# Two causal attention layers, each followed by a routed expert feed-forward layer

A Trainium2 kernel in raw Bass, and a series of changes to it. Each change is traced through the code, then its result is given.

The kernel normalizes 1024 tokens, runs an attention layer and a routed expert layer, and then a second pair of the same kind. Each engine has its own program, and PE, ACT, DVE and Pool walk one list of attention steps per layer that `put` places by unit and step. PSUM banks are shared out by `Ring`: a plan order gives each use a bank, PE counts `full`, and the emptying engine counts `free`. `exp_scores` puts the causal mask into a bank by a matmul and adds the scores less their row maximum; ACT takes the exponent into one of six `pT` tiles, and PE's `value` multiplies them with the values and sums them. Semaphores order the engines, and in many places also instructions of one engine.

## The inputs

The reference program's inputs, by name, type and shape:

~~~text
L0_attn_x: float32 [4, 256, 256]
L0_attn_Wq: float32 [256, 512]
L0_attn_Wk: float32 [256, 128]
L0_attn_Wv: float32 [256, 128]
L0_attn_Wo: float32 [512, 256]
L0_attn_lambda_q1: float32 [16]
L0_attn_lambda_k1: float32 [16]
L0_attn_lambda_q2: float32 [16]
L0_attn_lambda_k2: float32 [16]
L0_attn_gn_w: float32 [512]
L0_attn_gn_b: float32 [512]
L0_ffn_gate_w: float32 [16, 256]
L0_ffn_w1: float32 [16, 176, 256]
L0_ffn_w2: float32 [16, 256, 176]
L0_ffn_w3: float32 [16, 176, 256]
L0_ffn_sw1: float32 [352, 256]
L0_ffn_sw2: float32 [256, 352]
L0_ffn_sw3: float32 [352, 256]
L1_attn_Wqkv: float32 [768, 256]
L1_attn_bqkv: float32 [768]
L1_attn_Wo: float32 [256, 256]
L1_attn_bo: float32 [256]
L1_ffn_gate_weight: float32 [8, 256]
L1_ffn_w1: float32 [8, 256, 256]
L1_ffn_w2: float32 [8, 256, 256]
~~~

## The kernel

This version passes the check below. Parts that the changes do not touch are left out, as marked.

~~~python
from contextlib import ExitStack
import concourse.bass as bass
from concourse import mybir
import numpy as np
P = 128
ALU = mybir.AluOpType
ACT = mybir.ActivationFunctionType
F32 = mybir.dt.float32
I32 = mybir.dt.int32
U32 = mybir.dt.uint32
BF16 = mybir.dt.bfloat16
AX_X = mybir.AxisListType.X
BATCH, SEQ, D = 4, 256, 256
TILES = BATCH * SEQ // P
HALVES = SEQ // P
KD = D // P
DH = 16
EPS = 1e-5
LAMBDA_INIT = 0.2
MASKED = -1e30
PARTS = 3
STACK = 6 * DH
DEEP = STACK + PARTS
SCALE = DH ** -0.5
E0, SHARED, F0 = 16, 2, 176
EXPERTS0 = E0 + SHARED
FH = F0 // 2
TOP = 2
TOKENS = BATCH * SEQ
SLOT_TILES0 = (TOP * TOKENS + E0 * (P - 1)) // P
E1, F1 = 8, 256
CAPACITY = 160
SCHEDULE = (
    dict(project=((0, 1), (0, 2)), rotate=((0, 2), (0, 3)), split=(1, 1), stack=(1, 1),
         parts=((2, 1), (2, 2), (2, 3), (3, 1), (3, 2)), next_tile=4, rows=((3, 1), (8, 1)),
         recip=(1, 1), norm=((2, 2), (3, 2), (4, 2), (5, 2)), mean=(6, 1), variance=(6, 3), scale=(7, 2),
         out=((7, 3), (8, 1)), logits=(0, 3), choose=(1, 3), ranks=(3, 3),
         send=tuple((16 + i, 3) for i in range(8)), down=()),
    dict(project=((0, 1), (0, 2)), rotate=((0, 2), (0, 3)), split=(0, 3), stack=(0, 3),
         parts=((1, 1), (1, 2), (1, 2), (1, 3)), next_tile=2, rows=((1, 3), (4, 1)),
         recip=(1, 1), norm=((1, 2), (1, 3)), mean=None, variance=None, scale=None,
         out=((3, 2), (3, 3)), logits=(0, 3), choose=(1, 3), ranks=(3, 3),
         send=tuple((8 + i // 2, 3) for i in range(8)), down=(21, 21, 21, 22, 22, 22, 23, 23)),
)
SLOTS1 = E1 * CAPACITY
SLOT_TILES1 = SLOTS1 // P
QUAD = 32
QUADS = P // QUAD
UNITS_MAX = 8
ROPE_COLS = HALVES * 2 * DH
C_IDENT, C_ROPE = 0, P
C_IOTA = C_ROPE + 2 * ROPE_COLS
C_SLOT1 = C_IOTA + E0
C_SPARE = C_SLOT1 + E1
C_HEAD = C_SPARE + TILES
C_PICK = C_HEAD + P
C_ODD = C_PICK + (UNITS_MAX + 1) * QUAD
C_NEG1 = C_KEPT = C_ODD + 2
C_TRIU = C_NEG1 + P
C_FILLED = C_TABLES = C_TRIU + P
C_BEFORE = C_FILLED + TILES
C_TILE = C_BEFORE + E0 * E0
C_COLS = C_TILE + SLOT_TILES0
def constants():
    c = np.zeros((P, C_COLS), np.float32)
    r = np.arange(P)
    c[:, C_IDENT:C_IDENT + P] = np.eye(P)
    c[:, C_NEG1:C_NEG1 + P] = np.where(r[None, :] > r[:, None], MASKED, 0.0)
    c[:, C_TRIU:C_TRIU + P] = r[:, None] <= r[None, :]
# ... lines 70 to 94 left out
class Ring:
    def __init__(self, banks, full, **free):
        self.banks, self.full, self.free, self.order, self.at = banks, full, free, [], {}
    def plan(self, key, engine):
        ordinal = 1 + sum(e == engine for e, _ in self.order)
        self.at[key] = len(self.order)
        self.order.append((engine, ordinal))
    def bank(self, key):
        return self.banks[self.at[key] % len(self.banks)]
    def wait_free(self, pe, key):
        before = self.at[key] - len(self.banks)
        if before >= 0:
            engine, ordinal = self.order[before]
            pe.wait_ge(self.free[engine], ordinal)
    def wait_full(self, eng, key):
        eng.wait_ge(self.full, self.at[key] + 1)
    def emptied(self, key):
        engine, ordinal = self.order[self.at[key]]
        return self.free[engine], ordinal
    def wait_drained(self, pe, keys=None):
        for name, s in self.free.items():
            n = sum(self.order[at][0] == name for key, at in self.at.items() if keys is None or key in keys)
            if n:
                pe.wait_ge(s, n)
def program(nc, x_d, consts_d, wqkv0_d, wo0_d, lam_d, gn_d, gate0_d, w13_d, w2_d,
            wqkv1_d, bqkv_d, wo1_d, bo_d, gate1_d, f1a_d, f1b_d, out_d, x0_slots_d, y0_slots_d, x1_slots_d, y1_slots_d):
    with ExitStack() as ctx:
        def sb(name, shape, dt=F32):
            return ctx.enter_context(nc.sbuf_tensor(name, shape, dt))
        def sem(name):
            return ctx.enter_context(nc.semaphore(name))
        banks = [ctx.enter_context(nc.psum_tensor(f"bank{i}", [P, 512], F32)) for i in range(8)]
        class Arena:
            def __init__(self, name, words):
                self.t, self.words, self.at = sb(name, [P, words]), words, 0
# ... lines 130 to 141 left out
            def restart(self):
                self.at = 0
# ... lines 144 to 197 left out
        def qk_piece(words, groups):
            return words[:, 0:groups * SEQ // 2].bitcast(BF16).rearrange("p (g t) -> p g t", t=SEQ)
# ... lines 200 to 262 left out
        r8a, r8b = small[:, 96:104], small[:, 104:112]
        lam2, lamx, lam = small[:, 112:114], small[:, 114:116], small[:, 116:117]
        lam_rows = small[:, 117:118]
        gn_stats = small[:, 200:224].rearrange("p (c s) -> p c s", s=6)
        gn_mv = small[:, 224:232].rearrange("p (c s) -> p c s", s=2)
        gn_mean, gn_vin, gn_ve, gn_rs, gn_t = (small[:, 232 + 4 * k:236 + 4 * k] for k in range(5))
        gn_scale, gn_bias = small[:, 252:256], small[:, 92:96]
        minus_half = small[:, 88:92]
        def attention_state(n, maps, kgroups, vheads, vwidth, kof):
            a = Stage()
            a.n, a.maps, a.units, a.groups = n, maps, maps // 4, maps + kgroups
            a.vheads, a.vw, a.kof = vheads, vwidth, kof
            a.tgroups = a.groups // 8
            a.pairs = a.units // 2
            a.wide = 2 * SEQ if n == 0 else SEQ
            p = f"a{n}_"
            a.pj = Ring(banks[0:2], sem(p + "pj_full"), act=sem(p + "pj_free_act"), dve=sem(p + "pj_free_dve"))
            a.s = Ring(banks[2:4], sem(p + "s_full"), dve=sem(p + "s_free"))
            a.st = Ring(banks[4:6], sem(p + "st_full"), act=sem(p + "st_free"))
            a.po = Ring(banks[7:8], sem(p + "po_full"), act=sem(p + "po_free_act"))
            a.valued = sem(p + "valued")
            a.sums_free = sem(p + "sums_free")
            a.onorm = sem(p + "onorm")
            a.stacked = sem(p + "stacked")
            a.nmax = sem(p + "nmax")
            a.rows = [sem(p + "rows0"), sem(p + "rows1")]
            a.ones = sem(p + "ones")
            a.stat = sem(p + "stat")
            a.gpow, a.z = sem(p + "gpow"), sem(p + "z")
            a.scaled = sem(p + "scaled")
            a.ones_all = len(qkT[n]) + (len(padded1) if n else 0)
            a.split = sem(p + "split")
            u = a.units
            queries, keys = list(range(maps // 8)), list(range(maps // 8, a.tgroups))
            a.order = keys + queries
            c = SCHEDULE[n]
            slots = [[[], [], [], []] for _ in range((BATCH + 4) * u)]
            def put(at, step, base=0):
                slots[base + at[0]][at[1]].append(step)
            for b in range(BATCH):
                here = b * u
                for half in range(HALVES):
                    i, base = 2 * b + half, here + half * c["next_tile"]
                    for at, use in zip(c["project"], ("q", "kv")):
                        put(at, ("project", (i, use)), base)
                    for at, use in zip(c["rotate"], ("q", "kv")):
                        put(at, ("rotate", (i, use)), base)
                    if i == 0:
                        put(c["logits"], ("logits", n))
                    put(c["split"], ("split", i), base)
                    put(c["stack"], ("stack", i), base)
                    for at, g in zip(c["parts"], a.order):
                        put(at, ("part", (i, g)), base)
                    put(c["rows"][half], ("rows", i), here + u)
                    put(c["out"][half], ("out", i), here + 3 * u)
# ... lines 318 to 371 left out
        def rope_tables(a, half):
            at = C_ROPE + a.n * ROPE_COLS + half * 2 * DH
            return cst[:, at:at + DH], cst[:, at + DH:at + 2 * DH]
        def max_use(a, q):
            return (0, range(4 * q, 4 * q + 4)) if q < a.units else (1, range(2 * (q - a.units), 2 * (q - a.units) + 2))
        def beside_experts(a, n):
            at = n - 1
            return a.tail[at:at + 1] if at >= 0 else []
        def back_at(n, lag):
            return [t for t in range(TILES) if max(SLOT_TILES0 + 7 + t, SLOT_TILES0 + 4 + 2 * t) + lag == n]
        def hot_of(n):
            return ((sc0, E0), (sc1, E1))[n][0][:, 5, :].bitcast(BF16)[:, 0:TILES * (E0, E1)[n]]
        def values_of(a, b):
            kept = vals0[:, b] if a.n == 0 else padded1[b].rearrange("p (h n) -> p h n", h=HALVES)
            return kept.rearrange("p h (v w) -> p h v w", w=QUAD)
        def value_columns(a, b, keys, j, r):
            return values_of(a, b)[:, keys, j // 2 if a.n == 0 else 4 * j + r, :]
        def pick_of(a, j):
            at = C_PICK + QUAD * (UNITS_MAX if a.n == 1 and j == 0 else j)
            return cst[:, at:at + QUAD]
        sums = banks[6][:, 0:SEQ]
        def raw_of(a, p):
            return o_raw[:, p * a.wide:(p + 1) * a.wide]
        def bfv(bank):
            return bank[:, :].bitcast(BF16).rearrange("p (m t) -> p m t", t=P)
# ... lines 397 to 424 left out
        def _(sp):
# ... lines 426 to 447 left out
            def maximum_rows(a, tiles):
                for i in tiles:
                    b, half = divmod(i, HALVES)
                    sp.wait_ge(*a.pj.emptied(("rows", i)))
                    if b >= 3:
                        sp.wait_ge(a.st.full, a.st.at[(b - 3, a.units - 1, 2)] + 1)
                    for k in range(PARTS):
                        sp.dma_start(qkT[a.n][b % 3][STACK + k:STACK + k + 1, 0:a.maps, half * P:half * P + P],
                                     nT[k * a.maps:(k + 1) * a.maps, i % 2, :]).then_inc(a.rows[b % 2], 16)
            maximum_rows(attns[0], range(TILES))
            a0 = attns[0]
            a0.st.wait_full(sp, (2, a0.units - 1, 2))
            for e in range(late_w2, EXPERTS0, 5):
                sp.dma_start(w2[0:FH, e:e + 5], w2_d[:, e:e + 5]).then_inc(ld["w2"], 16)
            a0.st.wait_full(sp, (BATCH - 1, a0.units - 1, 2))
            sp.dma_start(x_again, x_d.rearrange("(t p) d -> p t d", p=P)).then_inc(ld["x2"], 16)
            sp.wait_ge(sent0, 16 * TOP * TILES)
            for n in range(SLOT_TILES0 + 5):
# ... lines 466 to 469 left out
                if n >= 5:
                    j = n - 5
                    sp.wait_ge(*m0.dn.emptied(j))
                    sp.dma_start(y0_slots_d[j * P:j * P + P, :], ys[:, j % 4, :]).then_inc(ys_stored[j % 4], 16)
            sp.wait_ge(*a0.pj.emptied(("o", TILES - 1)))
            sp.dma_start(wqkv[:, :, :], wqkv1_d).then_inc(ld["wqkv1"], 16)
            sp.dma_start(wo[:, 0:2, :], wo1_d).then_inc(ld["wo1"], 16)
# ... lines 477 to 485 left out
            for e in range(E1):
                for c, (at, n) in enumerate(DN1):
                    sp.wait_ge(*m1.dn.emptied((e, c)))
                    row = e * CAPACITY + at
                    sp.dma_start(y1_slots_d[row:row + n, :], ys1[0:n, e % 2, c, :]).then_inc(ys1_stored[e % 2], 16)
# ... lines 491 to 495 left out
        def _(pe):
            def layer_norm(q, xn_t):
                for g in range(TILES // 2):
                    q.tp.wait_free(pe, g)
                    bank = q.tp.bank(g)
                    for u in range(2):
                        i = 2 * g + u
                        pe.wait_ge(q.xn, i + 1)
                        for k in range(KD):
                            mm = nc.tensor.transpose(bank[:, (2 * u + k) * P:(2 * u + k + 1) * P],
                                                     xn_t[:, i, k * P:(k + 1) * P], ident)
                    mm.then_inc(q.tp.full, 1)
            def logits(a):
                pe.wait_ge(ld["gate"], 32)
                norms[a.n].tp.wait_drained(pe)
                key = ("logits", a.n)
                a.pj.wait_free(pe, key)
                experts, weights = ((E0, gate), (E1, gate1))[a.n]
                for i in range(TILES):
                    for k in range(KD):
                        mm = nc.tensor.matmul(a.pj.bank(key)[:, i * experts:(i + 1) * experts], xnT[:, k, i, :],
                                              weights[:, k, :], start=(k == 0), stop=(k == KD - 1))
                mm.then_inc(a.pj.full, 1)
            def project(a, i, use):
                cols = slice(0, 512) if use == "q" else slice(512, 768)
                key = (use, i)
                a.pj.wait_free(pe, key)
                for k in range(KD):
                    mm = nc.tensor.matmul(a.pj.bank(key)[:, 0:cols.stop - cols.start], xnT[:, k, i, :], wqkv[:, k, cols],
                                          start=(k == 0), stop=(k == KD - 1))
                mm.then_inc(a.pj.full, 1)
            def part(a, i, g):
                pe.wait_ge(a.stacked, i + 1)
                key = ("t", i, g)
                a.pj.wait_free(pe, key)
                for u in range(8):
                    mm = nc.tensor.transpose(bfv(a.pj.bank(key))[0:STACK, u, :],
                                             stack[:, 8 * g + u].rearrange("p s d -> p (s d)"), identb[:, :])
                mm.then_inc(a.pj.full, 1)
            def transposed(a, i, m):
                last = max(a.order.index(m // 8), max(a.order.index(g) for g in range(a.maps // 8, a.tgroups)))
                pe.wait_ge(*a.pj.emptied(("t", i, a.order[last])))
            def scores(a, b, q):
                half, ms = max_use(a, q)
# ... lines 540 to 542 left out
                    transposed(a, 2 * b, ms[-1])
                a.s.wait_free(pe, (b, q))
                bank = a.s.bank((b, q))
                n = P * (half + 1)
                view = bank[:, :].rearrange("p (m s) -> p m s", s=n)
                nc.tensor.matmul(view[:, :, half * P:half * P + P], identb[:, :],
                                 neg_ts[:, :].unsqueeze(1).to_broadcast([P, len(ms), P]),
                                 start=True, stop=False, skip_group_check=True)
                for u, m in enumerate(ms):
                    mm = nc.tensor.matmul(view[:, u, :], qk[0:STACK, m, half * P:half * P + P],
                                          qk[0:STACK, a.maps + a.kof(m), 0:n],
                                          start=False, stop=True, skip_group_check=True)
                    if m == ms[-1]:
                        mm.then_inc(a.s.full, 1)
            def exp_scores(a, b, j, u):
                qk = qkT[a.n][b % 3]
                if u == 0:
                    pe.wait_ge(a.rows[b % 2], 16 * PARTS * HALVES * (b // 2 + 1))
                    pe.wait_ge(a.ones, a.ones_all)
                key = (b, j, u)
                a.st.wait_free(pe, key)
                bank = a.st.bank(key)
                if u < 2:
                    keys, ms, t0, n = 0, (4 * j + 2 * u, 4 * j + 2 * u + 1), 0, SEQ
                else:
                    keys, ms, t0, n = 1, range(4 * j, 4 * j + 4), P, P
                view = bank[:, :].rearrange("p (m t) -> p m t", t=n)
                nc.tensor.matmul(view[:, :, 0:P], neg_ts[:, :], identb[:, :].unsqueeze(1).to_broadcast([P, len(ms), P]),
                                 start=True, stop=False, skip_group_check=True)
                if a.n == 0:
                    nc.tensor.matmul(view, qk[0:DEEP, a.maps + j, keys * P:keys * P + P],
                                     qk[0:DEEP, ms[0]:ms[-1] + 1, t0:t0 + n], start=False, stop=True,
                                     skip_group_check=True).then_inc(a.st.full, 1)
                    return
                for v, m in enumerate(ms):
                    mm = nc.tensor.matmul(view[:, v, :], qk[0:DEEP, a.maps + a.kof(m), keys * P:keys * P + P],
                                          qk[0:DEEP, m, t0:t0 + n], start=False, stop=True, skip_group_check=True)
                mm.then_inc(a.st.full, 1)
            def rows(a, i):
                pe.wait_ge(a.nmax, i + 1)
                key = ("rows", i)
                a.pj.wait_free(pe, key)
                n = PARTS * a.maps
                nc.tensor.transpose(bfv(a.pj.bank(key))[0:n, 0, :], nparts[:, i % 2, 0:n], identb[:, :])\
                    .then_inc(a.pj.full, 1)
            def value(a, b, j):
                p, c = divmod(j, 2)
                key = ("o", b, p)
                if c == 0:
                    a.po.wait_free(pe, key)
                if j == 0 and b >= 1:
                    pe.wait_ge(a.sums_free, b)
                pe.wait_ge(*a.st.emptied((b, j, 2)))
                probs = [pT[a.st.at[(b, j, u)] % 6] for u in range(3)]
                o0 = c * SEQ if a.n == 0 else 0
                first = a.n == 0 or c == 0
                for keys in range(2):
                    t0 = keys * P
                    moving = [probs[2][:, r * P:r * P + P] if keys else probs[r // 2][:, (r % 2) * SEQ:(r % 2) * SEQ + SEQ]
                              for r in range(QUADS)]
                    for r in range(QUADS):
                        q = QUAD * r
                        mm = nc.tensor.matmul(a.po.bank(key)[q:q + QUAD, o0 + t0:o0 + SEQ], value_columns(a, b, keys, j, r),
                                              moving[r], start=(first and keys == 0), stop=(keys == 1),
                                              tile_position=(0, q), skip_group_check=True)
                    if keys and c:
                        mm.then_inc(a.po.full, 1)
                    for r in range(QUADS):
                        q = QUAD * r
                        mm = nc.tensor.matmul(sums[q:q + QUAD, t0:SEQ], pick_of(a, j), moving[r],
                                              start=(j == 0 and keys == 0), stop=(j == a.units - 1 and keys == 1),
                                              tile_position=(0, q), skip_group_check=True)
                mm.then_inc(a.valued, 1)
            def head_statistic(a, kind, b):
                key = (kind, b)
                pe.wait_ge(a.stat, 2 * b + (1 if kind == "mean" else 2))
                a.pj.wait_free(pe, key)
                nc.tensor.matmul(a.pj.bank(key)[:, 0:4], head_mean, gn_mv[:, :, 0] if kind == "mean" else gn_vin,
                                 start=True, stop=True).then_inc(a.pj.full, 1)
            def out(a, i):
                b, half = divmod(i, HALVES)
                pe.wait_ge(*((a.z, b + 1) if a.n == 0 else (a.onorm, a.pairs * (b + 1))))
                pe.wait_ge(ld["wo" if a.n == 0 else "wo1"], 16)
                key = ("o", i)
                a.pj.wait_free(pe, key)
                for c in range(a.pairs):
                    mm = nc.tensor.matmul(a.pj.bank(key)[:, 0:D], zT[:, c, half * P:half * P + P], wo[:, c, :],
                                          start=(c == 0), stop=(c == a.pairs - 1))
                mm.then_inc(a.pj.full, 1)
            def ranks(a):
                q, experts, hot = norms[a.n], (E0, E1)[a.n], hot_of(a.n)
                pe.wait_ge(q.hot, 1)
                key = ("ranks", a.n)
                a.pj.wait_free(pe, key)
                for i in range(TILES + 1):
                    for j in range(min(i + 1, TILES)):
                        mm = nc.tensor.matmul(a.pj.bank(key)[:, i * experts:(i + 1) * experts],
                                              (triu if j == i else ones)[:, :], hot[:, j * experts:(j + 1) * experts],
                                              start=(j == 0), stop=(j == min(i, TILES - 1)))
                mm.then_inc(a.pj.full, 1)
            def down(e):
                for c, (at, n) in enumerate(DN1):
                    m1.dn.wait_free(pe, (e, c))
                    for f in range(2):
                        mm = nc.tensor.matmul(m1.dn.bank((e, c))[0:n, 0:D], gelT[:, e, f, at:at + n],
                                              f1b[:, e, f, :], start=(f == 0), stop=(f == 1))
                        if f == 1:
                            mm.then_inc(m1.dn.full, 1)
            def attention(a, steps):
                for kind, w in steps:
                    if kind == "project":
                        project(a, *w)
                    elif kind == "part":
                        part(a, *w)
                    elif kind == "max":
                        scores(a, *w)
                    elif kind == "exp":
                        exp_scores(a, *w)
                    elif kind == "rows":
                        rows(a, w)
                    elif kind == "down":
                        down(w)
                    elif kind == "value":
                        value(a, *w)
                    elif kind in ("mean", "variance"):
                        head_statistic(a, kind, w)
                    elif kind == "out":
                        out(a, w)
                    elif kind == "logits":
                        logits(a)
                    elif kind == "ranks":
                        ranks(a)
            def experts0():
                chosen = {}
                def turn_rows(n):
                    m0.xt.wait_free(pe, n)
                    pe.wait_ge(xs_loaded[n % 4], 16 * (n // 4 + 1))
                    for k in range(KD):
                        mm = nc.tensor.transpose(m0.xt.bank(n)[:, k * P:(k + 1) * P], xs[:, n % 4, k * P:(k + 1) * P], ident)
                    mm.then_inc(m0.xt.full, 1)
                def up(n):
                    m0.up.wait_free(pe, n)
                    if n < SLOT_TILES0:
                        e = pe.value_load(tile_expert[0:1, n:n + 1], min_val=0, max_val=E0 - 1)
                        chosen[n] = e
                        pe.wait_ge(*m0.xt.emptied(n))
                    for k in range(KD):
                        if n < SLOT_TILES0:
# ... lines 691 to 694 left out
                        mm = nc.tensor.matmul(m0.up.bank(n)[:, 0:2 * F0], x_t, w, start=(k == 0), stop=(k == KD - 1))
                    mm.then_inc(m0.up.full, 1)
                def turn_hidden(n):
                    pe.wait_ge(*m0.up.emptied(n))
                    m0.ht.wait_free(pe, n)
                    for f in range(2):
                        mm = nc.tensor.transpose(m0.ht.bank(n)[0:FH, f * P:(f + 1) * P],
                                                 hid[:, n % 2, f * FH:(f + 1) * FH], ident)
                    mm.then_inc(m0.ht.full, 1)
                def down(n):
                    pe.wait_ge(*m0.ht.emptied(n))
                    m0.dn.wait_free(pe, n)
                    if n == 0:
                        pe.wait_ge(attns[0].sums_free, BATCH)
                    for f in range(2):
# ... lines 710 to 713 left out
                        mm = nc.tensor.matmul(m0.dn.bank(n)[:, 0:D], hidT[0:FH, n % 2, f, :], w,
                                              start=(f == 0), stop=(f == 1))
                    mm.then_inc(m0.dn.full, 1)
                pe.wait_ge(ld["w13"], 16 * 6)
                pe.wait_ge(ld["w2"], 16 * 3)
# ... lines 719 to 767 left out
        def _(act):
            def copy(dst, src):
                return nc.scalar.activation(dst, src, ACT.Copy)
            def layer_norm(q):
                for g in range(TILES // 2):
                    q.tp.wait_full(act, g)
                    copy(xnT[:, :, 2 * g:2 * g + 2, :].rearrange("p k u t -> p u k t"),
                         q.tp.bank(g)[:, :].rearrange("p (u k t) -> p u k t", u=2, k=KD)).then_inc(q.tp.free["act"], 1)
            def attention(a, steps):
                for kind, w in steps:
                    if kind == "choose":
                        act.wait_ge(norms[a.n].expin, 1)
                        sc = (sc0, sc1)[a.n]
                        nc.scalar.activation(sc[:, 1, :], sc[:, 0, :], ACT.Exp).then_inc(norms[a.n].expd, 1)
                    elif kind == "part":
                        i, g = w
                        b, half = divmod(i, HALVES)
                        if b >= 3:
                            act.wait_ge(a.st.full, a.st.at[(b - 3, a.units - 1, 2)] + 1)
                        key = ("t", i, g)
                        a.pj.wait_full(act, key)
                        copy(qkT[a.n][b % 3][0:STACK, 8 * g:8 * g + 8, half * P:half * P + P],
                             bfv(a.pj.bank(key))[0:STACK, :, :]).then_inc(a.pj.free["act"], 1)
                    elif kind == "rows":
                        b = w // HALVES
                        if w >= 2:
                            for p in range(2):
                                done = [i for i in range(w - 1) if (i // HALVES) % 2 == p]
                                if done:
                                    act.wait_ge(a.rows[p], 16 * PARTS * len(done))
                        a.pj.wait_full(act, ("rows", w))
                        n = PARTS * a.maps
                        copy(nT[0:n, w % 2, :], bfv(a.pj.bank(("rows", w)))[0:n, 0, :]).then_inc(a.pj.free["act"], 1)
                    elif kind == "exp":
                        at = a.st.at[w]
                        if at >= 6:
                            act.wait_ge(a.valued, at // 3 - 1)
                        a.st.wait_full(act, w)
                        nc.scalar.activation(pT[at % 6], a.st.bank(w)[:, :], ACT.Exp, scale=SCALE)\
                            .then_inc(a.st.free["act"], 1)
                    elif kind == "value" and w[1] % 2:
                        b, p = w[0], w[1] // 2
                        key = ("o", b, p)
                        if b >= 1:
                            act.wait_ge(a.onorm, a.pairs * (b - 1) + p + 1)
                        a.po.wait_full(act, key)
                        copy(raw_of(a, p), a.po.bank(key)[:, 0:a.wide]).then_inc(a.po.free["act"], 1)
                        if p == a.pairs - 1:
                            if b >= 1:
                                act.wait_ge(a.onorm, a.pairs * b)
                            act.wait_ge(a.valued, a.units * (b + 1))
                            copy(inverse, sums).then_inc(a.sums_free, 1)
                    elif kind == "z":
                        act.wait_ge(a.scaled, w + 1)
                        for c in range(a.pairs):
                            last = nc.scalar.activation(zT[:, c, :], zT[:, c, :], ACT.Identity,
                                                        scale=gn_scale[:, c:c + 1], bias=gn_bias[:, c:c + 1])
                        last.then_inc(a.z, 1)
                    elif kind == "out" and a.n == 0:
                        a.pj.wait_full(act, ("o", w))
                        if w == 0:
                            act.wait_ge(sent0, 16 * TOP * TILES)
                        copy(xres[:, w, :], a.pj.bank(("o", w))[:, 0:D]).then_inc(a.pj.free["act"], 1)
# ... lines 831 to 834 left out
            def rows_turned(n):
                m0.xt.wait_full(act, n)
                if n >= 2:
                    m0.up.wait_full(act, n - 2)
                copy(xsT[:, n % 2, :, :], m0.xt.bank(n)[:, 0:KD * P].rearrange("p (k t) -> p k t", t=P))\
                    .then_inc(m0.xt.free["act"], 1)
            rows_turned(0)
            for n in range(N0 + 4):
# ... lines 843 to 850 left out
                if n < N0:
                    m0.up.wait_full(act, n)
                    if n >= 2:
                        act.wait_ge(*m0.up.emptied(n - 2))
                    nc.scalar.activation(silu_a[:, n % 2, :], m0.up.bank(n)[:, 0:F0], ACT.Silu).then_inc(m0.silu, 1)
                if n:
# ... lines 857 to 874 left out
                act.wait_ge(back1[i], 16)
                nc.scalar.activation(y_back1[:, i, :], y_back1[:, i, :], ACT.Silu, scale=weight1[:, i:i + 1])\
                    .then_inc(m1.g, 1)
            attention(attns[1], attns[1].tail)
        @block.gpsimd
        def _(pool):
            nc.gpsimd.memset(zeros, 0.0).then_inc(zeroed, 1)
            nc.gpsimd.memset(ones[:, :], 1.0).then_inc(s_ones, 1)
            nc.gpsimd.memset(minus_half, -0.5).then_inc(s_ones, 1)
            pool.wait_ge(s_ones, 2)
            zero_fill = pool.to_reg(0.0)
            def power(ready, n, done, count, dst, src, width):
                pool.wait_ge(ready, n)
                nc.gpsimd.tensor_tensor(dst, src, minus_half[:, 0:width], ALU.pow).then_inc(done, 1)
                pool.wait_ge(done, count)
            def ones_beside(a):
                if a.n == 1:
                    for kept in padded1:
                        nc.gpsimd.memset(kept, 0.0).then_inc(a.ones, 1)
                    pool.wait_ge(a.ones, len(padded1))
                for qk in qkT[a.n]:
                    nc.gpsimd.memset(qk[STACK:P, a.maps:a.groups, :], 1.0).then_inc(a.ones, 1)
                pool.wait_ge(a.ones, a.ones_all)
            def attention(a, steps):
                for kind, w in steps:
                    if kind == "variance":
                        power(*a.pj.emptied((kind, w)), a.gpow, w + 1, gn_rs, gn_ve, 4)
                    elif kind == "stack":
                        m, ng = a.maps, a.groups
                        pool.wait_ge(a.split, w + 1)
                        nc.gpsimd.tensor_copy(stack[:, 0:m, 1:3, :], stack[:, 0:m, 0:1, :].to_broadcast([P, m, 2, DH]))
                        nc.gpsimd.tensor_copy(stack[:, m:ng, 3, :], stack[:, m:ng, 0, :])
                        nc.gpsimd.tensor_copy(stack[:, m:ng, 5, :], stack[:, m:ng, 0, :])
                        nc.gpsimd.tensor_copy(stack[:, 0:m, 3, :], stack[:, 0:m, 4, :])
                        nc.gpsimd.tensor_copy(stack[:, m:ng, 1, :], stack[:, m:ng, 4, :])
                        nc.gpsimd.tensor_tensor(stack[:, 0:m, 5, :], rot_a[:, 0:m, :], stack[:, 0:m, 4, :], ALU.subtract)
                        nc.gpsimd.tensor_tensor(stack[:, m:ng, 2, :], rot_a[:, m:ng, :], stack[:, m:ng, 4, :], ALU.subtract)\
                            .then_inc(a.stacked, 1)
                        pool.wait_ge(a.stacked, w + 1)
                    elif kind == "send" and a.n == 0:
                        for c in range(TOP):
                            send(x0_slots_d, slot0[:, w, c:c + 1], xn[:, w, :], sent0)
                    elif kind == "send":
                        send(x1_slots_d, slot1_in[:, w:w + 1], xn1[:, w, :], sent1)
                    elif kind == "ranks":
                        pool.wait_ge(filled, 16 * (SLOT_TILES0 + SLOT_TILES1))
                        pool.wait_ge(norms[a.n].routed, 1)
            def send(slots_d, slot, src, done):
                nc.gpsimd.indirect_dma_start(slots_d, bass.IndirectOffsetOnAxis(ap=slot, axis=0), src, None)\
                    .then_inc(done, 16)
            def fetch(slots_d, slot, dst, done):
                nc.gpsimd.indirect_dma_start(dst, None, slots_d, bass.IndirectOffsetOnAxis(ap=slot, axis=0))\
                    .then_inc(done, 16)
            def layer_norm(q):
                for g in range(2):
                    power(q.veps, g + 1, q.pow, g + 1, rstd[:, 4 * g:4 * g + 4], veps[:, 4 * g:4 * g + 4], 4)
            layer_norm(norms[0])
            pool.wait_ge(norms[0].xn, TILES)
            ones_beside(attns[0])
            attention(attns[0], attns[0].steps + attns[0].tail)
            for k in range(4):
                pool.wait_ge(ys_stored[k], 16 * len(range(k, SLOT_TILES0, 4)))
            for i in range(TILES):
                for c in range(TOP):
                    fetch(y0_slots_d, slot0[:, i, c:c + 1], y_back[:, i, c, :], back0[i])
            layer_norm(norms[1])
            pool.wait_ge(norms[1].xn, TILES)
            ones_beside(attns[1])
            attention(attns[1], attns[1].steps + attns[1].last)
            for k in range(2):
                pool.wait_ge(ys1_stored[k], 16 * E1)
            for i in range(TILES):
                fetch(y1_slots_d, slot1_out[:, i:i + 1], y_back1[:, i, :], back1[i])
        @block.vector
        def _(dve):
            chain = [0]
            def link(ins):
                chain[0] += 1
                ins.then_inc(dve_c, 1)
                dve.wait_ge(dve_c, chain[0])
            def newton(y, v, t):
                link(nc.vector.tensor_tensor(t, y, y, ALU.mult))
                link(nc.vector.tensor_tensor(t, t, v, ALU.mult))
                link(nc.vector.tensor_scalar(t, t, -0.5, 1.5, ALU.mult, ALU.add))
                link(nc.vector.tensor_tensor(y, y, t, ALU.mult))
# ... lines 960 to 965 left out
            def normalize(q, x_t, xn_t, halves=(0, 1)):
                for g in halves:
# ... lines 968 to 970 left out
                    for i in range(4 * g, 4 * g + 4):
                        nc.vector.tensor_scalar(xn_t[:, i, :], x_t[:, i, :], mv[:, i, 0:1], rstd[:, i:i + 1],
                                                ALU.subtract, ALU.mult).then_inc(q.xn, 1)
            def router_views(n):
                experts, sc = ((E0, sc0), (E1, sc1))[n]
                def v(k):
                    return sc[:, k, :].rearrange("p (t e) -> p t e", e=experts)
                def over(x):
                    return x.unsqueeze(2).to_broadcast([P, TILES, experts])
                return v, over
            def logits(a):
                v, over = router_views(a.n)
                key, sc = ("logits", a.n), (sc0, sc1)[a.n]
                a.pj.wait_full(dve, key)
                nc.vector.tensor_copy(sc[:, 2, :], a.pj.bank(key)[:, 0:sc.shape[2]]).then_inc(a.pj.free["dve"], 1)
                dve.wait_ge(*a.pj.emptied(key))
                link(nc.vector.tensor_reduce(r8a, v(2), AX_X, ALU.max))
                nc.vector.tensor_tensor(v(0), v(2), over(r8a), ALU.subtract).then_inc(norms[a.n].expin, 1)
            def softmax(q, v, over):
                dve.wait_ge(q.expd, 1)
                link(nc.vector.tensor_reduce(r8b, v(1), AX_X, ALU.add))
                link(nc.vector.reciprocal(r8b, r8b))
                link(nc.vector.tensor_tensor(v(1), v(1), over(r8b), ALU.mult))
# ... lines 994 to 1000 left out
            def rotated(a, i, use):
# ... lines 1002 to 1015 left out
                if use == "q":
# ... lines 1017 to 1022 left out
                    nc.vector.tensor_tensor(rot_x, first, bqkv[:, 0:512].rearrange("p (g d) -> p g d", d=DH), ALU.add)\
                        .then_inc(a.pj.free["dve"], 1)
                    dve.wait_ge(*a.pj.emptied(key))
                    link(rotate(rot_x, 0, 32))
                elif a.n == 0:
# ... lines 1028 to 1030 left out
                else:
                    if i == 0:
                        dve.wait_ge(a.ones, len(padded1))
                    def by_parity(x, c, w0):
                        return x.rearrange("p (g c q) w -> p g c q w", g=a.pairs, c=2)[:, :, c, :, w0:w0 + DH]
# ... lines 1036 to 1040 left out
            def split(a, i):
                ng = a.groups
                dve.wait_ge(*a.pj.emptied(("kv", i)))
                link(nc.vector.tensor_tensor(rot_a[:, 0:ng, :], rot_a[:, 0:ng, :], rot_b[:, 0:ng, :], ALU.add))
                if i:
# ... lines 1046 to 1049 left out
            def row_max(a, b, q):
# ... lines 1051 to 1053 left out
                nc.vector.tensor_reduce(nmax[:, ms[0]:ms[-1] + 1], a.s.bank((b, q))[:, :].rearrange("p (m s) -> p m s", s=n),
                                        AX_X, ALU.max, negate=True).then_inc(a.s.free["dve"], 1)
                last = a.units - 1 if half == 0 else 3 * a.units - 1
                if q != last:
# ... lines 1058 to 1069 left out
            def recip(a, b):
                dve.wait_ge(a.sums_free, b + 1)
                link(nc.vector.reciprocal(inverse, inverse))
                if a.n == 0:
                    link(nc.vector.tensor_scalar(inverse, inverse, lam_rows, None, ALU.mult))
# ... lines 1075 to 1108 left out
            def variance(a, b):
                a.pj.wait_full(dve, ("variance", b))
                nc.vector.tensor_scalar(gn_ve, a.pj.bank(("variance", b))[:, 0:4], EPS, None, ALU.add)\
                    .then_inc(a.pj.free["dve"], 1)
# ... lines 1113 to 1139 left out
                def table(at, n):
                    return tables[:, at - C_TABLES:at - C_TABLES + n]
                def cells(a, b):
                    return tally[:, 0:a * b].rearrange("p (a b) -> p a b", b=b)
# ... lines 1144 to 1170 left out
            def choose1():
                v, over = router_views(1)
                softmax(norms[1], v, over)
                first_largest(v, over, E1, v(2), v(3))
                nc.vector.tensor_copy(hot_of(1), sc1[:, 3, :]).then_inc(norms[1].hot, 1)
# ... lines 1176 to 1202 left out
            def attention(a, steps):
                for kind, w in steps:
                    if kind == "down":
                        rows_out(w)
                    elif kind == "rotate":
                        rotated(a, *w)
                    elif kind == "split":
                        split(a, w)
                    elif kind == "max":
                        row_max(a, *w)
                    elif kind == "recip":
                        recip(a, w)
                    elif kind == "norm":
                        norm(a, *w)
                    elif kind == "logits":
                        logits(a)
                    elif kind == "choose":
                        (choose0, choose1)[w]()
                    elif kind == "ranks":
                        (slots0, slots1)[w](a)
                    elif kind == "mean":
                        mean(a, w)
                    elif kind == "variance":
                        variance(a, w)
                    elif kind == "scale":
                        scale(a, w)
                    elif kind == "out" and a.n == 1:
                        a.pj.wait_full(dve, ("o", w))
                        nc.vector.tensor_tensor(s1[:, w, :], a.pj.bank(("o", w))[:, 0:D], bo, ALU.add)\
                            .then_inc(a.pj.free["dve"], 1)
# ... lines 1233 to 1312 left out
def kernel(**inputs):
    import concourse.bacc as bacc
    from concourse.bass_utils import run_bass_kernel_spmd as run
    def f(name):
        return np.asarray(inputs[name])
    def kt(a, parts=P):
        return a.reshape(a.shape[0] // parts, parts, a.shape[1]).transpose(1, 0, 2)
    H, KV = 16, 4
# ... lines 1321 to 1355 left out
    args = [nc.dram_tensor(n, a.shape, F32, kind="ExternalInput").ap() for n, a in arrays.items()]
    out = nc.dram_tensor("out", (BATCH * SEQ, D), F32, kind="ExternalOutput").ap()
    slots = [nc.dram_tensor(n, (rows, D), F32, kind="Internal").ap()
# ... lines 1359 to 1364 left out
~~~

## The check

Each version is built for the chip and then run in the instruction-level simulator with its race detector on. The run must end, and the outputs must be finite and agree with the reference within bounds. A version can fail by a data race (a PSUM bank conflict among them), a semaphore race, a deadlock, NaN or inf, wrong values, a read of memory that it has not written, or a refusal by the build. The simulator fills memory that was never written with NaN and refuses most reads of bytes that still belong to an earlier tile.

## Change 1, to the kernel above

~~~diff
--- before.py
+++ after.py
@@ -39,7 +39,7 @@
     dict(project=((0, 1), (0, 2)), rotate=((0, 2), (0, 3)), split=(0, 3), stack=(0, 3),
          parts=((1, 1), (1, 2), (1, 2), (1, 3)), next_tile=2, rows=((1, 3), (4, 1)),
          recip=(1, 1), norm=((1, 2), (1, 3)), mean=None, variance=None, scale=None,
-         out=((3, 2), (3, 3)), logits=(0, 3), choose=(1, 3), ranks=(3, 3),
+         out=((2, 2), (2, 3)), logits=(0, 3), choose=(1, 3), ranks=(3, 3),
          send=tuple((8 + i // 2, 3) for i in range(8)), down=(21, 21, 21, 22, 22, 22, 23, 23)),
 )
 SLOTS1 = E1 * CAPACITY
@@ -287,6 +287,7 @@
             a.nmax = sem(p + "nmax")
             a.rows = [sem(p + "rows0"), sem(p + "rows1")]
             a.ones = sem(p + "ones")
+            a.cut = sem(p + "cut")
             a.stat = sem(p + "stat")
             a.gpow, a.z = sem(p + "gpow"), sem(p + "z")
             a.scaled = sem(p + "scaled")
@@ -567,16 +568,13 @@
                 else:
                     keys, ms, t0, n = 1, range(4 * j, 4 * j + 4), P, P
                 view = bank[:, :].rearrange("p (m t) -> p m t", t=n)
-                nc.tensor.matmul(view[:, :, 0:P], neg_ts[:, :], identb[:, :].unsqueeze(1).to_broadcast([P, len(ms), P]),
-                                 start=True, stop=False, skip_group_check=True)
                 if a.n == 0:
                     nc.tensor.matmul(view, qk[0:DEEP, a.maps + j, keys * P:keys * P + P],
-                                     qk[0:DEEP, ms[0]:ms[-1] + 1, t0:t0 + n], start=False, stop=True,
-                                     skip_group_check=True).then_inc(a.st.full, 1)
+                                     qk[0:DEEP, ms[0]:ms[-1] + 1, t0:t0 + n], start=True, stop=True).then_inc(a.st.full, 1)
                     return
                 for v, m in enumerate(ms):
                     mm = nc.tensor.matmul(view[:, v, :], qk[0:DEEP, a.maps + a.kof(m), keys * P:keys * P + P],
-                                          qk[0:DEEP, m, t0:t0 + n], start=False, stop=True, skip_group_check=True)
+                                          qk[0:DEEP, m, t0:t0 + n], start=True, stop=True)
                 mm.then_inc(a.st.full, 1)
             def rows(a, i):
                 pe.wait_ge(a.nmax, i + 1)
@@ -592,7 +590,7 @@
                     a.po.wait_free(pe, key)
                 if j == 0 and b >= 1:
                     pe.wait_ge(a.sums_free, b)
-                pe.wait_ge(*a.st.emptied((b, j, 2)))
+                pe.wait_ge(a.cut, a.st.at[(b, j, 2)] + 1)
                 probs = [pT[a.st.at[(b, j, u)] % 6] for u in range(3)]
                 o0 = c * SEQ if a.n == 0 else 0
                 first = a.n == 0 or c == 0
@@ -899,6 +897,14 @@
                 for kind, w in steps:
                     if kind == "variance":
                         power(*a.pj.emptied((kind, w)), a.gpow, w + 1, gn_rs, gn_ve, 4)
+                    elif kind == "exp":
+                        maps, n = (2, SEQ) if w[2] < 2 else (4, P)
+                        pool.wait_ge(*a.st.emptied(w))
+                        probs = pT[a.st.at[w] % 6].rearrange("p (m t) -> p m t", t=n)[:, :, 0:P]
+                        nc.gpsimd.affine_select(probs, probs, [[0, maps], [1, P]], ALU.is_ge, zero_fill, base=0,
+                                                channel_multiplier=-1).then_inc(a.cut, 1)
+                        if w[2] == 2:
+                            pool.wait_ge(a.cut, a.st.at[w] + 1)
                     elif kind == "stack":
                         m, ng = a.maps, a.groups
                         pool.wait_ge(a.split, w + 1)
@@ -929,7 +935,6 @@
                 for g in range(2):
                     power(q.veps, g + 1, q.pow, g + 1, rstd[:, 4 * g:4 * g + 4], veps[:, 4 * g:4 * g + 4], 4)
             layer_norm(norms[0])
-            pool.wait_ge(norms[0].xn, TILES)
             ones_beside(attns[0])
             attention(attns[0], attns[0].steps + attns[0].tail)
             for k in range(4):
~~~

The change drops the mask matmuls from `exp_scores`, zeroes the masked part of `pT` with `affine_select` counted by `a.cut`, removes Pool's wait on `norms[0].xn`, and moves the second schedule's `out` one unit earlier. Two things are to be checked: whether each `out` step's wait on `a.onorm` can be met by steps placed before it, and whether `value` reads `pT` only after `affine_select`.

`out` for `attns[1]` waits for `a.pairs * (b + 1)` on `a.onorm`. In that schedule `norm` stands at `((1, 2), (1, 3))`, one unit below the new `((2, 2), (2, 3))`, so on the same base, which is set in lines left out, the wait looks back. Each select adds one to `a.cut` and `value` waits for `a.st.at[(b, j, 2)] + 1`, so its three tiles are cut first.

What decides is `a.pj`. `wo[:, 0:2, :]` holds two pairs, so `u` is 4. `project` of (7, "q") is at unit 14, step 1; its `rotate` and the moved `out` 0 are both at unit 14, step 2. PE fills q 7 first: if its `dve` ordinal is N, o 0 has N + 1. `put` appended `out` 0 with `b` 0 and the `rotate` with `b` 3, so DVE empties o 0 first.

That makes N. The write of `rot_x` makes N + 1, yet `dve.wait_ge(*a.pj.emptied(key))` asks for N, already there. `link(rotate(rot_x, 0, 32))` reads unordered; the Trainium skill's VectorE page says such a same-engine read can be stale. Step 3 repeats this order, `out` 1 before the `rotate` of (7, "kv"), later.

Verdict: it fails with a data race.

Result: the version failed with a data race.

~~~text
RaceCondition: Single-core race (core 0)
READ(work) without proper synchronization with prior op WRITE(work) which is DVE instruction #762, but this READ is only synchronized with DVE instructions through #761.
Prior Instruction I-9146 : DVE TensorTensor wait:S[a1_stacked]>=7 out=[dt.float32@work_set+18048:[[21664, 128], [1, 512]]] in=[dt.float32@bank1_set:[[512, 128], [1, 512]], dt.float32@shared_set:[[1024, 128], [1, 512]]] op=AluOpType.add  update:S[a1_pj_free_dve]++1
Current Instruction I-9148 : DVE TensorTensor wait:S[a1_pj_free_dve]>=17 out=[dt.float32@work_set+12160:[[21664, 128], [1, 512]]] in=[dt.float32@work_set+18048:[[21664, 128], [1, 512]], dt.float32@cst_set+224:[[706, 128], [0, 32], [1, 16]]] op=AluOpType.mult 
~~~

## Change 2, to the kernel above

~~~diff
--- before.py
+++ after.py
@@ -287,6 +287,7 @@
             a.nmax = sem(p + "nmax")
             a.rows = [sem(p + "rows0"), sem(p + "rows1")]
             a.ones = sem(p + "ones")
+            a.cut = sem(p + "cut")
             a.stat = sem(p + "stat")
             a.gpow, a.z = sem(p + "gpow"), sem(p + "z")
             a.scaled = sem(p + "scaled")
@@ -567,12 +568,9 @@
                 else:
                     keys, ms, t0, n = 1, range(4 * j, 4 * j + 4), P, P
                 view = bank[:, :].rearrange("p (m t) -> p m t", t=n)
-                nc.tensor.matmul(view[:, :, 0:P], neg_ts[:, :], identb[:, :].unsqueeze(1).to_broadcast([P, len(ms), P]),
-                                 start=True, stop=False, skip_group_check=True)
                 if a.n == 0:
                     nc.tensor.matmul(view, qk[0:DEEP, a.maps + j, keys * P:keys * P + P],
-                                     qk[0:DEEP, ms[0]:ms[-1] + 1, t0:t0 + n], start=False, stop=True,
-                                     skip_group_check=True).then_inc(a.st.full, 1)
+                                     qk[0:DEEP, ms[0]:ms[-1] + 1, t0:t0 + n], start=True, stop=True).then_inc(a.st.full, 1)
                     return
                 for v, m in enumerate(ms):
                     mm = nc.tensor.matmul(view[:, v, :], qk[0:DEEP, a.maps + a.kof(m), keys * P:keys * P + P],
@@ -592,7 +590,7 @@
                     a.po.wait_free(pe, key)
                 if j == 0 and b >= 1:
                     pe.wait_ge(a.sums_free, b)
-                pe.wait_ge(*a.st.emptied((b, j, 2)))
+                pe.wait_ge(a.cut, a.st.at[(b, j, 2)] + 1)
                 probs = [pT[a.st.at[(b, j, u)] % 6] for u in range(3)]
                 o0 = c * SEQ if a.n == 0 else 0
                 first = a.n == 0 or c == 0
@@ -899,6 +897,14 @@
                 for kind, w in steps:
                     if kind == "variance":
                         power(*a.pj.emptied((kind, w)), a.gpow, w + 1, gn_rs, gn_ve, 4)
+                    elif kind == "exp":
+                        maps, n = (2, SEQ) if w[2] < 2 else (4, P)
+                        pool.wait_ge(*a.st.emptied(w))
+                        probs = pT[a.st.at[w] % 6].rearrange("p (m t) -> p m t", t=n)[:, :, 0:P]
+                        nc.gpsimd.affine_select(probs, probs, [[0, maps], [1, P]], ALU.is_ge, zero_fill, base=0,
+                                                channel_multiplier=-1).then_inc(a.cut, 1)
+                        if w[2] == 2:
+                            pool.wait_ge(a.cut, a.st.at[w] + 1)
                     elif kind == "stack":
                         m, ng = a.maps, a.groups
                         pool.wait_ge(a.split, w + 1)
~~~

The change removes the mask matmul from `exp_scores`, gives the `attns[0]` matmul `start=True`, and has Pool zero the masked part of `pT` with `affine_select` before `value`. Two things are to be checked: whether the `attns[1]` matmuls with `start=False` leave only the current scores in `a.st`'s bank, and whether the wait on `a.cut` covers all three `pT` tiles that `value` reads.

For `attns[1]` the mask matmul held the only `start=True` in `exp_scores`; the matmuls left have `start=False`. The PSUM page of the Trainium skill says that such a matmul adds wherever the written bit is set, and that only TensorE instructions change the bits, so ACT's reads clear nothing. `a.st` goes round two banks, and every tile covers all 512 columns. So in batches 0 to 2 each tile after the first two adds onto the one two places earlier, which already holds the sum of those before it in that bank.

The `PARTS` rows subtract a maximum taken under the mask; a score whose key lies after its query is bounded by nothing. Tiles with `u == 2` put such scores in columns that are columns `P:SEQ` of a map when `u < 2`, so they enter unmasked places too.

Pool adds one to `a.cut` per tile in order and `value` waits for `a.st.at[(b, j, 2)] + 1`, so all three tiles are covered. That does not help: `ACT.Exp` of the growing sums, at `SCALE` 0.25, leaves the finite range past about 355.

Verdict: it produces NaN or inf.

Result: the version produced NaN or inf.

~~~text
NonfiniteError: work has 2 nonfinite elements, 0.006103515625%
~~~

## Change 3, to the kernel above

~~~diff
--- before.py
+++ after.py
@@ -287,6 +287,7 @@
             a.nmax = sem(p + "nmax")
             a.rows = [sem(p + "rows0"), sem(p + "rows1")]
             a.ones = sem(p + "ones")
+            a.cut = sem(p + "cut")
             a.stat = sem(p + "stat")
             a.gpow, a.z = sem(p + "gpow"), sem(p + "z")
             a.scaled = sem(p + "scaled")
@@ -567,16 +568,13 @@
                 else:
                     keys, ms, t0, n = 1, range(4 * j, 4 * j + 4), P, P
                 view = bank[:, :].rearrange("p (m t) -> p m t", t=n)
-                nc.tensor.matmul(view[:, :, 0:P], neg_ts[:, :], identb[:, :].unsqueeze(1).to_broadcast([P, len(ms), P]),
-                                 start=True, stop=False, skip_group_check=True)
                 if a.n == 0:
                     nc.tensor.matmul(view, qk[0:DEEP, a.maps + j, keys * P:keys * P + P],
-                                     qk[0:DEEP, ms[0]:ms[-1] + 1, t0:t0 + n], start=False, stop=True,
-                                     skip_group_check=True).then_inc(a.st.full, 1)
+                                     qk[0:DEEP, ms[0]:ms[-1] + 1, t0:t0 + n], start=True, stop=True).then_inc(a.st.full, 1)
                     return
                 for v, m in enumerate(ms):
                     mm = nc.tensor.matmul(view[:, v, :], qk[0:DEEP, a.maps + a.kof(m), keys * P:keys * P + P],
-                                          qk[0:DEEP, m, t0:t0 + n], start=False, stop=True, skip_group_check=True)
+                                          qk[0:DEEP, m, t0:t0 + n], start=True, stop=True)
                 mm.then_inc(a.st.full, 1)
             def rows(a, i):
                 pe.wait_ge(a.nmax, i + 1)
@@ -899,6 +897,14 @@
                 for kind, w in steps:
                     if kind == "variance":
                         power(*a.pj.emptied((kind, w)), a.gpow, w + 1, gn_rs, gn_ve, 4)
+                    elif kind == "exp":
+                        maps, n = (2, SEQ) if w[2] < 2 else (4, P)
+                        pool.wait_ge(*a.st.emptied(w))
+                        probs = pT[a.st.at[w] % 6].rearrange("p (m t) -> p m t", t=n)[:, :, 0:P]
+                        nc.gpsimd.affine_select(probs, probs, [[0, maps], [1, P]], ALU.is_ge, zero_fill, base=0,
+                                                channel_multiplier=-1).then_inc(a.cut, 1)
+                        if w[2] == 2:
+                            pool.wait_ge(a.cut, a.st.at[w] + 1)
                     elif kind == "stack":
                         m, ng = a.maps, a.groups
                         pool.wait_ge(a.split, w + 1)
~~~

The change replaces the mask matmul in `exp_scores` by an `affine_select` on Pool that zeroes the masked part of `pT` and counts on `a.cut`. Two things are to be checked: whether `value`'s wait on `a.st.emptied` orders its reads of `pT` after `affine_select`, and whether unmasked scores that `ACT.Exp` takes to large values leave nothing but zero in the masked part.

`a.st.emptied((b, j, 2))` names ACT's counter, raised by `.then_inc(a.st.free["act"], 1)` after each exponent. For unit (0, 0) ACT raises it to 1, 2 and 3 over `pT` tiles 0, 1 and 2. Pool's selects on these tiles wait for 1, 2 and 3, and PE's `value` waits for 3. At 3, PE may read tile 0 while Pool's select on it is still running or still queued. `a.cut` counts the selects, but its one wait is Pool's own, under `if w[2] == 2`. No line orders PE's read of `pT` after Pool's write.

`affine_select` keeps elements with column minus partition at least 0 and writes `zero_fill`, 0.0, elsewhere, by position. A large exponent there does become zero, but PE can read it before that and add in keys after the query.

A second weak point is ACT's refill: at tile 8 it waits for `a.valued` 1 and for `a.st.full`, and neither counts the select on tile 2. It comes later, because it needs `value` of unit (0, 0) to have finished, and that one already reads too early.

Verdict: it fails with a data race.

Result: the version failed with a data race.

~~~text
RaceCondition: Single-core race (core 0)
READ(work) without proper synchronization with prior op WRITE(work) which is Pool instruction #44, but this READ is only synchronized with Pool instructions through #41.
Prior Instruction I-6913 :  PL TensorScalarAffineSelect wait:S[a0_st_free]>=1 out=[dt.float32@work_set+13440:[[21664, 128], [256, 2], [1, 128]]] in=[R[Pool_zero], dt.float32@work_set+13440:[[21664, 128], [256, 2], [1, 128]]] base=0 pattern=[[0, 2], [1, 128]] channel_multiplier=-1 compare_op=AluOpType.is_ge fill_value=nan  update:S[a0_cut]++1
[cut]
~~~

## Change 4, to the kernel above

~~~diff
--- before.py
+++ after.py
@@ -287,6 +287,7 @@
             a.nmax = sem(p + "nmax")
             a.rows = [sem(p + "rows0"), sem(p + "rows1")]
             a.ones = sem(p + "ones")
+            a.cut = sem(p + "cut")
             a.stat = sem(p + "stat")
             a.gpow, a.z = sem(p + "gpow"), sem(p + "z")
             a.scaled = sem(p + "scaled")
@@ -899,6 +900,14 @@
                 for kind, w in steps:
                     if kind == "variance":
                         power(*a.pj.emptied((kind, w)), a.gpow, w + 1, gn_rs, gn_ve, 4)
+                    elif kind == "exp":
+                        maps, n = (2, SEQ) if w[2] < 2 else (4, P)
+                        pool.wait_ge(*a.st.emptied(w))
+                        probs = pT[a.st.at[w] % 6].rearrange("p (m t) -> p m t", t=n)[:, :, 0:P]
+                        nc.gpsimd.affine_select(probs, probs, [[0, maps], [1, P]], ALU.is_ge, zero_fill, base=0,
+                                                channel_multiplier=-1).then_inc(a.cut, 1)
+                        if w[2] == 2:
+                            pool.wait_ge(a.cut, a.st.at[w] + 1)
                     elif kind == "stack":
                         m, ng = a.maps, a.groups
                         pool.wait_ge(a.split, w + 1)
@@ -929,7 +938,6 @@
                 for g in range(2):
                     power(q.veps, g + 1, q.pow, g + 1, rstd[:, 4 * g:4 * g + 4], veps[:, 4 * g:4 * g + 4], 4)
             layer_norm(norms[0])
-            pool.wait_ge(norms[0].xn, TILES)
             ones_beside(attns[0])
             attention(attns[0], attns[0].steps + attns[0].tail)
             for k in range(4):
~~~

The change keeps the mask matmuls, adds a Pool `affine_select` over each `pT` tile that counts on `a.cut`, and removes Pool's wait on `norms[0].xn`. Two things are to be checked: whether the `memset` calls of `ones_beside` touch only bytes of `qkT[0]` that no other engine still uses, and whether `value` reads each `pT` tile in order with Pool's write to it.

The `memset` calls write `qk[STACK:P, a.maps:a.groups, :]`, rows 96 to 127 of the key columns. ACT's `part` writes rows `0:STACK`. `maximum_rows` writes from row `STACK` on, but in columns `0:a.maps`. `exp_scores` reads the rows that were set only after `a.ones` reaches `a.ones_all`. These uses stay apart; the lines that place `qkT` in memory are left out.

In `value` the wait is still `a.st.emptied((b, j, 2))`, ACT's counter. For unit (0, 0) it asks for 3. Pool's select on tile 0 starts from a count of 1 and rewrites columns `0:P` of both maps in place. PE is released by ACT's third increment, with no wait on `a.cut`, and takes the same columns as its moving operand. PE's read and Pool's write are unordered: a race on `pT`.

The mask matmuls remain, so masked entries are zero before the select, and this read by itself would see equal values either way. ACT's refill of tile 2, at tile 8, waits for `a.valued` 1 and for `a.st.full`, neither of which counts selects, so a late select could put old data over it; it lies behind `value`'s first read.

Verdict: it fails with a data race.

Result: the version failed with a data race.

~~~text
RaceCondition: Single-core race (core 0)
READ(work) without proper synchronization with prior op WRITE(work) which is Pool instruction #44, but this READ is only synchronized with Pool instructions through #41.
Prior Instruction I-7056 :  PL TensorScalarAffineSelect wait:S[a0_st_free]>=1 out=[dt.float32@work_set+13440:[[21664, 128], [256, 2], [1, 128]]] in=[R[Pool_zero], dt.float32@work_set+13440:[[21664, 128], [256, 2], [1, 128]]] base=0 pattern=[[0, 2], [1, 128]] channel_multiplier=-1 compare_op=AluOpType.is_ge fill_value=nan  update:S[a0_cut]++1
[cut]
~~~

## Change 5, to the kernel above

This one passes the check and is taken as given; a later change starts from it.

~~~diff
--- before.py
+++ after.py
@@ -929,7 +929,6 @@
                 for g in range(2):
                     power(q.veps, g + 1, q.pow, g + 1, rstd[:, 4 * g:4 * g + 4], veps[:, 4 * g:4 * g + 4], 4)
             layer_norm(norms[0])
-            pool.wait_ge(norms[0].xn, TILES)
             ones_beside(attns[0])
             attention(attns[0], attns[0].steps + attns[0].tail)
             for k in range(4):
~~~

## Change 6, on top of change 5

~~~diff
--- before.py
+++ after.py
@@ -287,6 +287,7 @@
             a.nmax = sem(p + "nmax")
             a.rows = [sem(p + "rows0"), sem(p + "rows1")]
             a.ones = sem(p + "ones")
+            a.cut = sem(p + "cut")
             a.stat = sem(p + "stat")
             a.gpow, a.z = sem(p + "gpow"), sem(p + "z")
             a.scaled = sem(p + "scaled")
@@ -567,16 +568,13 @@
                 else:
                     keys, ms, t0, n = 1, range(4 * j, 4 * j + 4), P, P
                 view = bank[:, :].rearrange("p (m t) -> p m t", t=n)
-                nc.tensor.matmul(view[:, :, 0:P], neg_ts[:, :], identb[:, :].unsqueeze(1).to_broadcast([P, len(ms), P]),
-                                 start=True, stop=False, skip_group_check=True)
                 if a.n == 0:
                     nc.tensor.matmul(view, qk[0:DEEP, a.maps + j, keys * P:keys * P + P],
-                                     qk[0:DEEP, ms[0]:ms[-1] + 1, t0:t0 + n], start=False, stop=True,
-                                     skip_group_check=True).then_inc(a.st.full, 1)
+                                     qk[0:DEEP, ms[0]:ms[-1] + 1, t0:t0 + n], start=True, stop=True).then_inc(a.st.full, 1)
                     return
                 for v, m in enumerate(ms):
                     mm = nc.tensor.matmul(view[:, v, :], qk[0:DEEP, a.maps + a.kof(m), keys * P:keys * P + P],
-                                          qk[0:DEEP, m, t0:t0 + n], start=False, stop=True, skip_group_check=True)
+                                          qk[0:DEEP, m, t0:t0 + n], start=True, stop=True)
                 mm.then_inc(a.st.full, 1)
             def rows(a, i):
                 pe.wait_ge(a.nmax, i + 1)
@@ -592,7 +590,7 @@
                     a.po.wait_free(pe, key)
                 if j == 0 and b >= 1:
                     pe.wait_ge(a.sums_free, b)
-                pe.wait_ge(*a.st.emptied((b, j, 2)))
+                pe.wait_ge(a.cut, a.st.at[(b, j, 2)] + 1)
                 probs = [pT[a.st.at[(b, j, u)] % 6] for u in range(3)]
                 o0 = c * SEQ if a.n == 0 else 0
                 first = a.n == 0 or c == 0
@@ -899,6 +897,14 @@
                 for kind, w in steps:
                     if kind == "variance":
                         power(*a.pj.emptied((kind, w)), a.gpow, w + 1, gn_rs, gn_ve, 4)
+                    elif kind == "exp":
+                        maps, n = (2, SEQ) if w[2] < 2 else (4, P)
+                        pool.wait_ge(*a.st.emptied(w))
+                        probs = pT[a.st.at[w] % 6].rearrange("p (m t) -> p m t", t=n)[:, :, 0:P]
+                        nc.gpsimd.affine_select(probs, probs, [[0, maps], [1, P]], ALU.is_ge, zero_fill, base=0,
+                                                channel_multiplier=-1).then_inc(a.cut, 1)
+                        if w[2] == 2:
+                            pool.wait_ge(a.cut, a.st.at[w] + 1)
                     elif kind == "stack":
                         m, ng = a.maps, a.groups
                         pool.wait_ge(a.split, w + 1)
~~~

The change removes the mask matmul from `exp_scores`, starts each score matmul afresh, has Pool zero the masked part of `pT` with `affine_select`, and makes `value` wait on `a.cut`. Two things are to be checked: whether Pool's in-order `exp`, `stack` and `variance` waits can all be met without a cycle, and whether the masked part of `pT` is zero whatever `ACT.Exp` wrote there.

Pool's `exp` waits for `a.st.emptied(w)`, which ACT raises in the same step. ACT there waits for `a.st.full` and for `a.valued` at `at // 3 - 1`, a `value` two units back. `stack` waits for `a.split`, put just before it at the same offset; `variance` waits for DVE in its own step. Those who wait for Pool stand later: `part` begins at (2, 1) against `stack` at (1, 1), and at (1, 1) against (0, 3). PE fills a unit's three tiles before its `value`, which waited for their emptying before. All these waits stay within one step or point back in one list, so the new ones close no circle.

`affine_select` writes 0.0 by position wherever the column is below the partition. For `w[2] < 2`, keys 0–127 face queries 0–255, and only columns `0:P` of the two maps need it; for `w[2] == 2` all four maps of 128 columns do. Each select adds one to `a.cut`; `value` waits for `a.st.at[(b, j, 2)] + 1`, thus for all three. ACT's refill six tiles on waits for that `value`.

Verdict: it passes the check.

Result: the version passed the check.

## Change 7, on top of change 6

~~~diff
--- before.py
+++ after.py
@@ -568,9 +568,12 @@
                 else:
                     keys, ms, t0, n = 1, range(4 * j, 4 * j + 4), P, P
                 view = bank[:, :].rearrange("p (m t) -> p m t", t=n)
+                nc.tensor.matmul(view[:, :, 0:P], neg_ts[:, :], identb[:, :].unsqueeze(1).to_broadcast([P, len(ms), P]),
+                                 start=True, stop=False, skip_group_check=True)
                 if a.n == 0:
                     nc.tensor.matmul(view, qk[0:DEEP, a.maps + j, keys * P:keys * P + P],
-                                     qk[0:DEEP, ms[0]:ms[-1] + 1, t0:t0 + n], start=True, stop=True).then_inc(a.st.full, 1)
+                                     qk[0:DEEP, ms[0]:ms[-1] + 1, t0:t0 + n], start=False, stop=True,
+                                     skip_group_check=True).then_inc(a.st.full, 1)
                     return
                 for v, m in enumerate(ms):
                     mm = nc.tensor.matmul(view[:, v, :], qk[0:DEEP, a.maps + a.kof(m), keys * P:keys * P + P],
~~~

The change restores the mask matmul in `exp_scores` for both attentions and makes the `attns[0]` score matmul accumulate onto it, leaving the `attns[1]` matmuls at `start=True` and Pool's `affine_select` in place. Two things are to be checked: whether the `attns[1]` matmuls may open a group in the bank the mask matmul left at `stop=False`, and whether `pT` carries the causal mask for `attns[1]`.

The mask matmul carries `start=True, stop=False, skip_group_check=True`, so it asks for no group check. Each `attns[1]` matmul behind it is a group of one, `start=True, stop=True`. On the Trainium skill's PSUM page the end flag has no observable effect, and a first matmul clears the bank's bits and overwrites its own output; the mask's unfinished sum, for which no group check is asked, does not hinder it. Two maps of 256 columns or four of 128 make 512, so the loop overwrites every column the mask wrote, and nothing is added. For `attns[0]` the mask sets bits in `0:P` of each map; the score matmul adds there and overwrites the rest.

The scores of `attns[1]` thus reach `ACT.Exp` bare. Pool waits for `a.st.emptied(w)` and `affine_select` writes 0.0 wherever the column is below the partition, the key after its query. `value` waits on `a.cut` for `a.st.at[(b, j, 2)] + 1`, one count per select, so PE reads three cut tiles. ACT's refill waits for `a.valued`, behind that `value`. In `attns[0]` the select puts zeros on zeros.

Verdict: it passes the check.

Result: the version passed the check.

## Change 8, to the kernel above

~~~diff
--- before.py
+++ after.py
@@ -287,6 +287,7 @@
             a.nmax = sem(p + "nmax")
             a.rows = [sem(p + "rows0"), sem(p + "rows1")]
             a.ones = sem(p + "ones")
+            a.cut = sem(p + "cut")
             a.stat = sem(p + "stat")
             a.gpow, a.z = sem(p + "gpow"), sem(p + "z")
             a.scaled = sem(p + "scaled")
@@ -576,7 +577,7 @@
                     return
                 for v, m in enumerate(ms):
                     mm = nc.tensor.matmul(view[:, v, :], qk[0:DEEP, a.maps + a.kof(m), keys * P:keys * P + P],
-                                          qk[0:DEEP, m, t0:t0 + n], start=False, stop=True, skip_group_check=True)
+                                          qk[0:DEEP, m, t0:t0 + n], start=True, stop=True)
                 mm.then_inc(a.st.full, 1)
             def rows(a, i):
                 pe.wait_ge(a.nmax, i + 1)
~~~

The change allocates a semaphore `a.cut` and gives the per-map score matmuls of `attns[1]` in `exp_scores` `start=True` without `skip_group_check`, after the mask matmul. Two things are to be checked: whether those matmuls may start in a bank whose mask group is at `stop=False`, and whether the values of `neg_ts` are part of the scores that `ACT.Exp` reads from `a.st`'s bank.

The mask matmul in `exp_scores` has `start=True, stop=False, skip_group_check=True`, so it asks for no group check. The per-map matmuls then start with `start=True, stop=True`. A matmul flagged as first clears the written bits of its bank and overwrites its output, and the sum left open there is the mask matmul's, which asked for no group check. So they may start, and no error comes from that.

`view[:, v, :]` spans all `n` columns of a map: two times 256 or four times 128, the full 512. `neg_ts` had been put into columns `0:P` of each map, and every one of these is overwritten instead of added to. The bank that `ACT.Exp` reads holds bare scores. The mask in `scores` enters only the row maximum. Pool's `attention` has branches for `variance`, `stack`, `send` and `ranks`, none of which touches `pT`; `a.cut` is only allocated.

`value` then multiplies `pT` as it stands and adds it into `sums`. Query 0 should weigh one key and weighs 128; each query of a diagonal tile but its last takes in later keys. The output of `attns[1]` is not causal, so its values are wrong.

Verdict: it gives wrong values.

Result: the version gave wrong values.

~~~text
output 0 (4, 256, 256): relative error 1.518e-01 (under 2e-2 is asked for); farthest at (1, 17, 174): 37.98967742919922 for -133.0489044189453
~~~
